# First raw-Bass version of the group-normalised gated 3x3 convolution block: five hand-synchronised engine programs with split-fp16 matmuls

A Trainium2 kernel in raw Bass, reviewed for correctness before it was run.

## The reference

~~~python
import numpy as np
import jax
import jax.numpy as jnp
def _softmax(x, axis=-1):
    return jax.nn.softmax(x, axis=axis)
def _gelu(x):
    return jax.nn.gelu(x, approximate=True)
def _silu(x):
    return jax.nn.silu(x)
def _sigmoid(x):
    return jax.nn.sigmoid(x)
def _layernorm(x, axis=-1, eps=1e-5):
    m = jnp.mean(x, axis=axis, keepdims=True)
    v = jnp.var(x, axis=axis, keepdims=True)
    return (x - m) / jnp.sqrt(v + eps)
def _scatter_add(tgt, idx, src, axis=0):
    return tgt.at[idx].add(src)
def _segment_sum(src, seg, n):
    return jax.ops.segment_sum(src, seg, n)
kernel_name = 'mk_conv_preact_d1_conv_nchw256_3f8388'
def setup_inputs(seed: int = 0):
    np.random.seed(seed)
    _w = jnp.asarray
    def _rec_inputs():
        import jax
        import jax.numpy as jnp
        _gk = jax.random.key(seed)
        x = 7.22e-05 + 1 * jax.random.normal(jax.random.fold_in(_gk, 1), (8, 256, 64, 64), jnp.float32)
        return x
    x = _rec_inputs()
    def _L0_conv_setup():
        import jax, jax.numpy as jnp
        import numpy as np
        K = 3
        def _extract_patches(x):
            b, n, h, w = x.shape
            xp = jnp.pad(x, ((0, 0), (0, 0), (1, 1), (1, 1)))
            slices = [xp[:, :, i:i + h, j:j + w] for i in range(K) for j in range(K)]
            return jnp.stack(slices, axis=2)
        def _conv3x3(x, w, b):
            y = jax.lax.conv_general_dilated(x, w, window_strides=(1, 1), padding=((1, 1), (1, 1)), dimension_numbers=('NCHW', 'OIHW', 'NCHW'))
            return y + b[None, :, None, None]
        key = jax.random.key(seed)
        ks = jax.random.split(key, 6)
        b, n, h, w = (8, 256, 64, 64)
        cout, r = (256, 4)
        cm = n // r
        s = lambda fan: 1.0 / np.sqrt(fan)
        return {'x': jax.random.normal(ks[0], (b, n, h, w), jnp.float32), 'w_c1': jax.random.normal(ks[1], (cm, n), jnp.float32) * s(n), 'b_c1': jnp.zeros((cm,), jnp.float32), 'w_c2': jax.random.normal(ks[2], (n, cm), jnp.float32) * s(cm), 'b_c2': jnp.zeros((n,), jnp.float32), 'w_d1': jax.random.normal(ks[3], (cm, n, 3, 3), jnp.float32) * s(n * 9), 'b_d1': jnp.zeros((cm,), jnp.float32), 'w_d2': jax.random.normal(ks[4], (K * K, cm), jnp.float32) * s(cm), 'b_d2': jnp.zeros((K * K,), jnp.float32), 'W': jax.random.normal(ks[5], (cout, n, K * K), jnp.float32) * s(n * K * K)}
    _L0_conv_all = _L0_conv_setup()
    _L0_conv_in = {k: v for k, v in _L0_conv_all.items() if k in ('w_c1', 'b_c1', 'w_c2', 'b_c2', 'w_d1', 'b_d1', 'w_d2', 'b_d2', 'W', )}
    del _L0_conv_all
    return {
        "x": x,
        "L0_conv_w_c1": _L0_conv_in["w_c1"],
        "L0_conv_b_c1": _L0_conv_in["b_c1"],
        "L0_conv_w_c2": _L0_conv_in["w_c2"],
        "L0_conv_b_c2": _L0_conv_in["b_c2"],
        "L0_conv_w_d1": _L0_conv_in["w_d1"],
        "L0_conv_b_d1": _L0_conv_in["b_d1"],
        "L0_conv_w_d2": _L0_conv_in["w_d2"],
        "L0_conv_b_d2": _L0_conv_in["b_d2"],
        "L0_conv_W": _L0_conv_in["W"],
    }
def reference(x, L0_conv_w_c1, L0_conv_b_c1, L0_conv_w_c2, L0_conv_b_c2, L0_conv_w_d1, L0_conv_b_d1, L0_conv_w_d2, L0_conv_b_d2, L0_conv_W):
    import jax
    import jax.numpy as jnp
    def _L0_conv_ref(x, w_c1, b_c1, w_c2, b_c2, w_d1, b_d1, w_d2, b_d2, W):
        import jax, jax.numpy as jnp
        import numpy as np
        K = 3
        def _extract_patches(x):
            b, n, h, w = x.shape
            xp = jnp.pad(x, ((0, 0), (0, 0), (1, 1), (1, 1)))
            slices = [xp[:, :, i:i + h, j:j + w] for i in range(K) for j in range(K)]
            return jnp.stack(slices, axis=2)
        def _conv3x3(x, w, b):
            y = jax.lax.conv_general_dilated(x, w, window_strides=(1, 1), padding=((1, 1), (1, 1)), dimension_numbers=('NCHW', 'OIHW', 'NCHW'))
            return y + b[None, :, None, None]
        yc = jax.nn.relu(jnp.einsum('bnhw,mn->bmhw', x, w_c1) + b_c1[None, :, None, None])
        c = jnp.einsum('bmhw,nm->bnhw', yc, w_c2) + b_c2[None, :, None, None]
        yd = jax.nn.relu(_conv3x3(x, w_d1, b_d1))
        d = jnp.einsum('bmhw,km->bkhw', yd, w_d2) + b_d2[None, :, None, None]
        patches = _extract_patches(x)
        attn = 1.0 + jnp.tanh(d[:, None, :, :, :] + c[:, :, None, :, :])
        out = jnp.einsum('bnkhw,onk->bohw', patches * attn, W)
        return out
    def _gn(v, G=32, eps=1e-5):
        B_, C_, H_, W_ = v.shape
        g = v.reshape(B_, G, C_ // G, H_, W_)
        m = jnp.mean(g, axis=(2, 3, 4), keepdims=True)
        s = jnp.var(g, axis=(2, 3, 4), keepdims=True)
        return ((g - m) / jnp.sqrt(s + eps)).reshape(v.shape)
    def _ln_c(v, eps=1e-6):
        m = jnp.mean(v, axis=1, keepdims=True)
        s = jnp.var(v, axis=1, keepdims=True)
        return (v - m) / jnp.sqrt(s + eps)
    def _ln_t(v, eps=1e-5):
        m = jnp.mean(v, axis=-1, keepdims=True)
        s = jnp.var(v, axis=-1, keepdims=True)
        return (v - m) / jnp.sqrt(s + eps)
    def _to_tokens(v):
        B_, C_, H_, W_ = v.shape
        return v.reshape(B_, C_, H_ * W_).transpose(0, 2, 1)
    def _from_tokens(t, like):
        B_, C_, H_, W_ = like.shape
        return t.transpose(0, 2, 1).reshape(B_, C_, H_, W_)
    x = x + _L0_conv_ref(_gn(x), L0_conv_w_c1, L0_conv_b_c1, L0_conv_w_c2, L0_conv_b_c2, L0_conv_w_d1, L0_conv_b_d1, L0_conv_w_d2, L0_conv_b_d2, L0_conv_W)
    return x
_drawn_inputs = setup_inputs
def setup_inputs(seed=0):
    import zlib
    import numpy as np
    out = dict(_drawn_inputs(seed))
    spreads = {'L0_conv_b_c1': (0.0, 0.1),
     'L0_conv_b_c2': (0.0, 0.1),
     'L0_conv_b_d1': (0.0, 0.302),
     'L0_conv_b_d2': (0.0, 0.1)}
    factors = {}
    for name, (base, spread) in spreads.items():
        noise = np.random.default_rng([zlib.crc32(name.encode()), seed]).standard_normal(out[name].shape)
        drawn = base * np.exp(spread * noise) if base else spread * noise
        out[name] = jnp.asarray(drawn.astype(out[name].dtype))
    for name, factor in factors.items():
        out[name] = (out[name] * factor).astype(out[name].dtype)
    return out
~~~

## The kernel

A first version; none has passed the check yet.

The kernel computes x + conv(gn(x)), with a gate 1 + tanh(c + d) on each channel and tap, for eight 256x64x64 images. Weights and activations are split into high and low fp16 parts so that three fast matmuls stand in for one fp32 product. The scores for successive taps are accumulated in place in PSUM through difference selectors. Loads, statistics, the hidden convolution and the gated convolution of neighbouring row pairs overlap through counting semaphores. VectorE and TensorE compute the group statistics, GpSimd takes the weight maxima across partitions and the power for the inverse root, and Newton's step refines that root.

~~~python
from contextlib import ExitStack
import concourse.bass as bass
from concourse import mybir
F32 = mybir.dt.float32
F16 = mybir.dt.float16
BF16 = mybir.dt.bfloat16
I32 = mybir.dt.int32
ALU = mybir.AluOpType
ACT = mybir.ActivationFunctionType
AX = mybir.AxisListType
P = 128
TAPS = 9
GROUP = 8
X_SCALE = 128.0
W_TOP = 2.0 ** 14
W_TINY = 1e-30
EPS = 1e-5
D_ROWS = 73
LEAD = 3
CONV_SLOTS = 7
def build(nc, x, w_d1, w_c1, w_out, w_s0, w_d2, vecs, delta, group_avg, out):
    B, C, R, COLS = x.shape
    H = C // P
    M = w_d1.shape[-1]
    BR = 512 // COLS
    N = BR * COLS
    PAIRS = R // (2 * BR)
    PR = 2 * BR
    SR, SC = PR + 2, COLS + 2
    STEPS = 2 * TAPS
    IMG = PAIRS * STEPS
    CHUNKS = H * R * COLS // 512
    assert H == 2 and M == 64 and N == 512 and IMG % 4 == 0 and PAIRS == 4
    x_v = x.rearrange("b (h p) (q r) c -> b q p h (r c)", p=P, q=PAIRS)
    out_v = out.rearrange("b (h p) (q r) c -> b q p h (r c)", p=P, q=PAIRS)
    with ExitStack() as ctx:
        def sb(name, shape, dt=F32):
            return ctx.enter_context(nc.sbuf_tensor(name, shape, dt))
        def ps(name, shape):
            return ctx.enter_context(nc.psum_tensor(name, shape, F32))
        def sem(name):
            return ctx.enter_context(nc.semaphore(name))
        xraw = sb("xraw", [P, 2, H, R * COLS])
        xn = sb("xn", [P, PAIRS, H, SR, SC])
        xh = sb("xh", [P, 2, H, SR, SC], F16)
        xl = sb("xl", [P, 2, H, SR, SC], F16)
        wh = sb("wh", [P, H, TAPS, C], F16)
        wl = sb("wl", [P, H, TAPS, C], F16)
        wdh = sb("wdh", [P, H, TAPS, M], F16)
        wdl = sb("wdl", [P, H, TAPS, M], F16)
        wch = sb("wch", [P, H, M], F16)
        wcl = sb("wcl", [P, H, M], F16)
        ws0 = sb("ws0", [P, 2, C])
        wd2 = sb("wd2", [P, 2, D_ROWS])
        dsel16 = sb("dsel16", [D_ROWS, TAPS - 1, P], F16)
        dsel = sb("dsel", [D_ROWS, TAPS - 1, P], BF16)
        gavg = sb("gavg", [P, P])
        vec = sb("vec", [P, 6])
        tbias = sb("tbias", [P, H])
        wmax = sb("wmax", [P, 3])
        wmaxall = sb("wmaxall", [P, 3])
        wexp = sb("wexp", [P, 3])
        wtmp = sb("wtmp", [P, 3])
        wscale = sb("wscale", [P, 3])
        wdescale = sb("wdescale", [P, 3])
        yscale = sb("yscale", [P, 2])
        bnst = sb("bnst", [P, H, CHUNKS // H, 6])
        chan = sb("chan", [P, H, 2])
        gmean = sb("gmean", [P, H])
        gdev = sb("gdev", [P, H])
        gdev2 = sb("gdev2", [P, H])
        gsq = sb("gsq", [P, H])
        gvar = sb("gvar", [P, H])
        ghalf = sb("ghalf", [P, H])
        grs = sb("grs", [P, H])
        gn1 = sb("gn1", [P, H])
        gn2 = sb("gn2", [P, H])
        gn3 = sb("gn3", [P, H])
        rstd = sb("rstd", [P, H])
        y = sb("y", [P, 2, N])
        dsb = sb("dsb", [D_ROWS, 2, N])
        dres = sb("dres", [D_ROWS, 2, N])
        dpart = sb("dpart", [D_ROWS, 2, 2, N], BF16)
        t = sb("t", [P, 2, H, N])
        u = sb("u", [P, 2, H, N])
        uh = sb("uh", [P, 4, H, N], F16)
        ul = sb("ul", [P, 4, H, N], F16)
        osb = sb("osb", [P, H, 2 * N])
        acc = ps("acc", [P, 2, 2, N])
        sc = ps("sc", [P, H, N])
        yp = ps("yp", [P, 2, N])
        spare = xraw[:, 1, :, :].rearrange("p h n -> p (h n)")
        nW, nD, nC = H * TAPS * C, H * TAPS * M, H * M
        wf = [spare[:, 0:nD], spare[:, nD:nD + nC], spare[:, nD + nC:nD + nC + nW]]
        w_hi = [wdh[:].rearrange("p h k m -> p (h k m)"), wch[:].rearrange("p h m -> p (h m)"),
                wh[:].rearrange("p h k m -> p (h k m)")]
        w_lo = [wdl[:].rearrange("p h k m -> p (h k m)"), wcl[:].rearrange("p h m -> p (h m)"),
                wl[:].rearrange("p h k m -> p (h k m)")]
        x_loaded = [sem(f"x_loaded{q}") for q in range(PAIRS)]
        w_loaded = [sem(f"w_loaded{n}") for n in range(3)]
        c_loaded = sem("c_loaded")
        zeroed = sem("zeroed")
        wmax_done = sem("wmax_done")
        wred_done = sem("wred_done")
        wscale_done = sem("wscale_done")
        whi_done = sem("whi_done")
        wlo_done = sem("wlo_done")
        const_done = sem("const_done")
        chain = sem("chain")
        bn_done = sem("bn_done")
        chan_done = sem("chan_done")
        gmean_done = sem("gmean_done")
        gcopy_done = sem("gcopy_done")
        gdev_done = sem("gdev_done")
        gsq_done = sem("gsq_done")
        gvar_done = sem("gvar_done")
        geps_done = sem("geps_done")
        gpow_done = sem("gpow_done")
        gnewton = sem("gnewton")
        xn_done = sem("xn_done")
        xh_done = sem("xh_done")
        xl_done = sem("xl_done")
        conv_done = sem("conv_done")
        y_done = sem("y_done")
        d_done = sem("d_done")
        dsb_done = sem("dsb_done")
        dstep = sem("dstep")
        dpart_done = sem("dpart_done")
        s_done = sem("s_done")
        t_done = sem("t_done")
        u_done = sem("u_done")
        hi_done = sem("hi_done")
        lo_done = sem("lo_done")
        used = sem("used")
        acc_done = sem("acc_done")
        drained = sem("drained")
        stored = sem("stored")
        U0, HI0, LO0, USED0, DR0, ST0 = 4, 2, 2, 4, 4, 16
        block = ctx.enter_context(nc.Block())
        def pairs_of(q):
            return (1 if q == 0 else 0), (SR - 1 if q == PAIRS - 1 else SR)
        @block.sync
        def _(sp):
            sp.sem_inc(stored, ST0)
            sp.dma_start(wf[0], w_d1.rearrange("p h k m -> p (h k m)")).then_inc(w_loaded[0], 16)
            sp.dma_start(wf[1], w_c1.rearrange("p h m -> p (h m)")).then_inc(w_loaded[1], 16)
            for q in range(PAIRS):
                sp.dma_start(xraw[:, 0, :, q * PR * COLS:(q + 1) * PR * COLS], x_v[0, q]).then_inc(x_loaded[q], 16)
            sp.dma_start(wf[2], w_out.rearrange("p h k m -> p (h k m)")).then_inc(w_loaded[2], 16)
            sp.wait_ge(wlo_done, 3)
            for q in range(PAIRS):
                sp.dma_start(xraw[:, 1, :, q * PR * COLS:(q + 1) * PR * COLS], x_v[1, q]).then_inc(x_loaded[q], 16)
            def image(i, load):
                for q in range(PAIRS):
                    sp.wait_ge(drained, 4 * (PAIRS * i + q) + 4 + DR0)
                    sp.dma_start(out_v[i, q], osb[:]).then_inc(stored, 16)
                    if load:
                        sp.dma_start(xraw[:, i % 2, :, q * PR * COLS:(q + 1) * PR * COLS],
                                     x_v[i + 2, q]).then_inc(x_loaded[q], 16)
            with sp.Fori(0, B - 2) as i:
                image(i, True)
            image(B - 2, False)
            image(B - 1, False)
            sp.wait_ge(stored, 16 * B * PAIRS + ST0)
        @block.gpsimd
        def _(pool):
            nc.gpsimd.memset(ghalf[:], -0.5)
            nc.gpsimd.memset(xn[:], 0.0).then_inc(zeroed, 1)
            for n in range(3):
                pool.wait_ge(wmax_done, n + 1)
                nc.gpsimd.partition_all_reduce(wmaxall[:, n:n + 1], wmax[:, n:n + 1], P,
                                               bass.bass_isa.ReduceOp.max).then_inc(wred_done, 1)
            def root(image):
                pool.wait_ge(geps_done, image + 1)
                nc.gpsimd.tensor_tensor(grs[:], gvar[:], ghalf[:], ALU.pow).then_inc(gpow_done, 1)
            with pool.Fori(0, B) as i:
                root(i)
        @block.scalar
        def _(act):
            act.dma_start(vec[:], vecs).then_inc(c_loaded, 16)
            act.dma_start(gavg[:], group_avg).then_inc(c_loaded, 16)
            act.dma_start(ws0[:], w_s0).then_inc(c_loaded, 16)
            act.dma_start(wd2[:], w_d2).then_inc(c_loaded, 16)
            act.dma_start(dsel16[:], delta).then_inc(c_loaded, 16)
            def weights_high(n):
                act.wait_ge(w_loaded[n], 16)
                act.wait_ge(wscale_done, n + 1)
                nc.scalar.activation(w_hi[n], wf[n], ACT.Copy, scale=wscale[:, n:n + 1]).then_inc(whi_done, 1)
            def tanh(g, l):
                for h in range(H):
                    act.wait_ge(s_done, 2 * g + h + 1)
                    act.wait_ge(u_done, 2 * (g - 2) + h + 1 + U0)
                    nc.scalar.activation(t[:, l % 2, h, :], sc[:, h, :], ACT.Tanh,
                                         bias=tbias[:, h:h + 1]).then_inc(t_done, 1)
            def high(g, l):
                act.wait_ge(u_done, 2 * g + 2 + U0)
                act.wait_ge(used, g - 3 + USED0)
                nc.scalar.activation(uh[:, l % 4, :, :], u[:, l % 2, :, :], ACT.Copy).then_inc(hi_done, 1)
            def x_high(p, q):
                act.wait_ge(xn_done, p + 1)
                nc.scalar.activation(xh[:, q % 2].rearrange("p h r c -> p (h r c)"),
                                     xn[:, q].rearrange("p h r c -> p (h r c)"), ACT.Copy).then_inc(xh_done, 1)
            def hidden(p):
                act.wait_ge(conv_done, p + 1)
                for b in range(2):
                    ins = nc.scalar.activation(y[:, b, :], yp[:, b, :], ACT.Relu,
                                               bias=vec[:, b:b + 1], scale=yscale[:, b:b + 1])
                ins.then_inc(y_done, 1)
            def tap_bias(p):
                act.wait_ge(d_done, p + 1)
                nc.scalar.activation(dsb[:], yp[0:D_ROWS, :, :], ACT.Identity,
                                     bias=vec[0:D_ROWS, 4:5]).then_inc(dsb_done, 1)
            act.wait_ge(c_loaded, 5 * 16)
            act.wait_ge(zeroed, 1)
            weights_high(0)
            weights_high(1)
            x_high(0, 0)
            act.wait_ge(const_done, 1)
            x_high(1, 1)
            weights_high(2)
            hidden(0)
            tap_bias(0)
            def image(i, last):
                for q in range(PAIRS):
                    for e in range(STEPS):
                        l = q * STEPS + e
                        g, p = IMG * i + l, PAIRS * i + q
                        tanh(g, l)
                        if l > 0:
                            high(g - 1, l - 1)
                        if e == 3 and not (last and q >= PAIRS - 2):
                            x_high(p + 2, (q + 2) % PAIRS)
                        if e == 12 and not (last and q == PAIRS - 1):
                            hidden(p + 1)
                        if e == 13 and not (last and q == PAIRS - 1):
                            tap_bias(p + 1)
                high(IMG * i + IMG - 1, IMG - 1)
            with act.Fori(0, B - 1) as i:
                image(i, False)
            image(B - 1, True)
        @block.vector
        def _(dve):
            for s, n in ((u_done, U0), (hi_done, HI0), (lo_done, LO0), (drained, DR0)):
                dve.sem_inc(s, n)
            links = [0]
            def link(ins):
                links[0] += 1
                ins.then_inc(chain, 1)
                dve.wait_ge(chain, links[0])
            def weight_scale(n):
                dve.wait_ge(w_loaded[n], 16)
                nc.vector.tensor_reduce(wmax[:, n:n + 1], wf[n], AX.X, ALU.max,
                                        apply_absolute_value=True).then_inc(wmax_done, 1)
            def weight_scale_2(n):
                dve.wait_ge(wred_done, n + 1)
                c = slice(n, n + 1)
                link(nc.vector.tensor_scalar(wtmp[:, c], wmaxall[:, c], W_TINY, None, ALU.max))
                link(nc.vector.tensor_scalar(wexp[:, c].bitcast(I32), wtmp[:, c].bitcast(I32), 0x7F800000, None,
                                             ALU.bitwise_and))
                link(nc.vector.tensor_scalar(wtmp[:, c], wexp[:, c], 1.0 / W_TOP, None, ALU.mult))
                nc.vector.tensor_scalar(wdescale[:, c], wexp[:, c], 1.0 / (W_TOP * X_SCALE), None, ALU.mult)
                nc.vector.reciprocal(wscale[:, c], wtmp[:, c]).then_inc(wscale_done, 1)
            def weights_low(n):
                dve.wait_ge(whi_done, n + 1)
                dve.wait_ge(wscale_done, n + 1)
                nc.vector.scalar_tensor_tensor(out=w_lo[n], in0=wf[n], scalar=wscale[:, n:n + 1], in1=w_hi[n],
                                               op0=ALU.mult, op1=ALU.subtract).then_inc(wlo_done, 1)
            def stats(image, par, c):
                q, r = divmod(c, CHUNKS // PAIRS)
                h, k = divmod(r, CHUNKS // PAIRS // H)
                n = q * (CHUNKS // PAIRS // H) + k
                if r == 0:
                    dve.wait_ge(x_loaded[q], 16 * image + 16)
                ins = nc.vector.bn_stats(bnst[:, h, n, :], xraw[:, par, h, 512 * n:512 * n + 512])
                if c == CHUNKS - 1:
                    ins.then_inc(bn_done, 1)
            def chan_stats(image):
                dve.wait_ge(bn_done, image + 1)
                for h in range(H):
                    ins = nc.vector.bn_aggr(chan[:, h, :], bnst[:, h].rearrange("p n s -> p (n s)"))
                ins.then_inc(chan_done, 1)
            def group_dev(image):
                dve.wait_ge(gmean_done, image + 1)
                nc.vector.tensor_copy(gmean[:], acc[:, 1, 0, 0:H]).then_inc(gcopy_done, 1)
                dve.wait_ge(gcopy_done, image + 1)
                nc.vector.tensor_tensor(gdev[:], chan[:, :, 0], gmean[:], ALU.subtract).then_inc(gdev_done, 1)
                dve.wait_ge(gdev_done, 2 * image + 1)
                nc.vector.tensor_tensor(gdev2[:], gdev[:], gdev[:], ALU.mult).then_inc(gdev_done, 1)
                dve.wait_ge(gdev_done, 2 * image + 2)
                nc.vector.tensor_tensor(gsq[:], gdev2[:], chan[:, :, 1], ALU.add).then_inc(gsq_done, 1)
            def group_eps(image):
                dve.wait_ge(gvar_done, image + 1)
                nc.vector.tensor_scalar(gvar[:], acc[:, 1, 0, 0:H], EPS, None, ALU.add).then_inc(geps_done, 1)
            def group_root(image):
                dve.wait_ge(gpow_done, image + 1)
                nc.vector.tensor_tensor(gn1[:], grs[:], grs[:], ALU.mult).then_inc(gnewton, 1)
                dve.wait_ge(gnewton, 4 * image + 1)
                nc.vector.tensor_tensor(gn2[:], gn1[:], gvar[:], ALU.mult).then_inc(gnewton, 1)
                dve.wait_ge(gnewton, 4 * image + 2)
                nc.vector.tensor_scalar(gn3[:], gn2[:], -0.5 * X_SCALE, 1.5 * X_SCALE, ALU.mult,
                                        ALU.add).then_inc(gnewton, 1)
                dve.wait_ge(gnewton, 4 * image + 3)
                nc.vector.tensor_tensor(rstd[:], grs[:], gn3[:], ALU.mult).then_inc(gnewton, 1)
            def normalise(image, par, p, q):
                dve.wait_ge(gnewton, 4 * image + 4)
                r0, r1 = pairs_of(q)
                for h in range(H):
                    src = xraw[:, par, h, (q * PR - 1 + r0) * COLS:(q * PR - 1 + r1) * COLS]
                    ins = nc.vector.tensor_scalar(xn[:, q, h, r0:r1, 1:1 + COLS],
                                                  src.rearrange("p (r c) -> p r c", c=COLS),
                                                  gmean[:, h:h + 1], rstd[:, h:h + 1], ALU.subtract, ALU.mult)
                ins.then_inc(xn_done, 1)
            def x_low(p, q):
                dve.wait_ge(xh_done, p + 1)
                nc.vector.tensor_tensor(xl[:, q % 2].rearrange("p h r c -> p (h r c)"),
                                        xn[:, q].rearrange("p h r c -> p (h r c)"),
                                        xh[:, q % 2].rearrange("p h r c -> p (h r c)"),
                                        ALU.subtract).then_inc(xl_done, 1)
            def split_taps(p, q):
                d = dpart[:, q % 2]
                dve.wait_ge(dsb_done, p + 1)
                nc.vector.tensor_copy(d, dsb[:]).then_inc(dstep, 1)
                dve.wait_ge(dstep, 3 * p + 1)
                nc.vector.tensor_tensor(dres[:], dsb[:], d, ALU.subtract).then_inc(dstep, 1)
                dve.wait_ge(dstep, 3 * p + 2)
                nc.vector.tensor_copy(d[0:32 + TAPS], dres[0:32 + TAPS]).then_inc(dstep, 1)
                dve.wait_ge(dstep, 3 * p + 3)
                nc.vector.tensor_tensor(d[0:TAPS], dres[0:TAPS], d[0:TAPS], ALU.subtract).then_inc(dpart_done, 1)
            def gate(g, l):
                q, e = divmod(l, STEPS)
                b, k = divmod(e, TAPS)
                dy, dx = divmod(k, 3)
                dve.wait_ge(hi_done, g - 1 + HI0)
                dve.wait_ge(lo_done, g - 1 + LO0)
                for h in range(H):
                    dve.wait_ge(t_done, 2 * g + h + 1)
                    nc.vector.scalar_tensor_tensor(
                        out=u[:, l % 2, h, :].rearrange("p (r c) -> p r c", c=COLS),
                        in0=t[:, l % 2, h, :].rearrange("p (r c) -> p r c", c=COLS), scalar=1.0,
                        in1=xn[:, q, h, b * BR + dy:b * BR + dy + BR, dx:dx + COLS],
                        op0=ALU.add, op1=ALU.mult).then_inc(u_done, 1)
            def low(g, l):
                dve.wait_ge(hi_done, g + 1 + HI0)
                nc.vector.tensor_tensor(ul[:, l % 4, :, :], u[:, l % 2, :, :], uh[:, l % 4, :, :],
                                        ALU.subtract).then_inc(lo_done, 1)
            def drain(par, n, q, b):
                dve.wait_ge(acc_done, n + 1)
                if b == 0:
                    dve.wait_ge(stored, 8 * n + ST0)
                for m in range(H):
                    a = (q * PR + b * BR) * COLS
                    nc.vector.scalar_tensor_tensor(out=osb[:, m, b * N:(b + 1) * N], in0=acc[:, b, m, :],
                                                   scalar=wdescale[:, 2:3], in1=xraw[:, par, m, a:a + N],
                                                   op0=ALU.mult, op1=ALU.add).then_inc(drained, 1)
            weight_scale(0)
            weight_scale(1)
            weight_scale_2(0)
            weight_scale_2(1)
            dve.wait_ge(c_loaded, 5 * 16)
            for b in range(2):
                for half, n in ((b, 0), (1 - b, 1)):
                    rows = slice(M * half, M * half + M)
                    nc.vector.tensor_copy(yscale[rows, b:b + 1], wdescale[rows, n:n + 1])
            for h in range(H):
                nc.vector.tensor_tensor(tbias[:, h:h + 1], vec[:, 2 + h:3 + h], vec[:, 5:6], ALU.add)
            nc.vector.tensor_copy(dsel[:], dsel16[:]).then_inc(const_done, 1)
            weights_low(0)
            weights_low(1)
            for c in range(CHUNKS):
                stats(0, 0, c)
            chan_stats(0)
            group_dev(0)
            group_eps(0)
            group_root(0)
            dve.wait_ge(zeroed, 1)
            normalise(0, 0, 0, 0)
            x_low(0, 0)
            normalise(0, 0, 1, 1)
            weight_scale(2)
            weight_scale_2(2)
            x_low(1, 1)
            weights_low(2)
            split_taps(0, 0)
            def image(i, last):
                for q in range(PAIRS):
                    p = PAIRS * i + q
                    dve.wait_ge(xn_done, p + 1)
                    for e in range(STEPS):
                        l = q * STEPS + e
                        g = IMG * i + l
                        gate(g, l)
                        if l > 0:
                            low(g - 1, l - 1)
                        if e == 1 and not (last and q >= PAIRS - 2):
                            if q < PAIRS - 2:
                                normalise(i, i % 2, p + 2, q + 2)
                            else:
                                normalise(i + 1, 1 - i % 2, p + 2, q + 2 - PAIRS)
                        if e == 3 and q > 0:
                            drain(i % 2, 2 * p - 1, q - 1, 1)
                        if e == 5 and not (last and q >= PAIRS - 2):
                            x_low(p + 2, (q + 2) % PAIRS)
                        if e == 12:
                            drain(i % 2, 2 * p, q, 0)
                        if e == 14 and not (last and q == PAIRS - 1):
                            split_taps(p + 1, q + 1)
                        if not last:
                            if q == 0 and 1 <= e <= CHUNKS:
                                stats(i + 1, 1 - i % 2, e - 1)
                            if q == 0 and e == STEPS - 1:
                                chan_stats(i + 1)
                            if q == 1 and e == 7:
                                group_dev(i + 1)
                            if q == 1 and e == 10:
                                group_eps(i + 1)
                            if q == 1 and e == 12:
                                group_root(i + 1)
                low(IMG * i + IMG - 1, IMG - 1)
                drain(i % 2, 2 * PAIRS * (i + 1) - 1, PAIRS - 1, 1)
            with dve.Fori(0, B - 1) as i:
                image(i, False)
            image(B - 1, True)
        @block.tensor
        def _(pe):
            pe.sem_inc(used, USED0)
            def scores(g, l, p):
                q, e = divmod(l, STEPS)
                b, k = divmod(e, TAPS)
                if k == 0 and b == 0:
                    pe.wait_ge(y_done, p + 1)
                if k == 1 and b == 0:
                    pe.wait_ge(dpart_done, p + 1)
                for h in range(H):
                    if not (isinstance(g, int) and g == 0):
                        pe.wait_ge(t_done, 2 * (g - 1) + h + 1)
                    if k == 0:
                        ins = nc.tensor.matmul(sc[:, h, :], ws0[:, b, h * P:(h + 1) * P], y[:, b, :],
                                               start=True, stop=True)
                    else:
                        ins = nc.tensor.matmul(sc[:, h, :], dsel[:, k - 1, :], dpart[:, q % 2, b, :],
                                               start=False, stop=True, skip_group_check=True)
                    ins.then_inc(s_done, 1)
            def outputs(g, l, n):
                b, k = divmod(l % STEPS, TAPS)
                pe.wait_ge(lo_done, g + 1 + LO0)
                if k == 0:
                    pe.wait_ge(drained, 2 * (n - 1) + DR0)
                for h in range(H):
                    for m in range(H):
                        cols = slice(m * P, (m + 1) * P)
                        for j, (w, v) in enumerate(((wh, uh), (wh, ul), (wl, uh))):
                            ins = nc.tensor.matmul(acc[:, b, m, :], w[:, h, k, cols], v[:, l % 4, h, :],
                                                   start=(k == 0 and h == 0 and j == 0),
                                                   stop=(k == TAPS - 1 and h == H - 1 and j == 2))
                ins.then_inc(used, 1)
                if k == TAPS - 1:
                    pe.wait_ge(used, g + 1 + USED0)
                    pe.sem_inc(acc_done, 1)
            slots = [(0, h, k, j) for h in range(H) for k in range(TAPS) for j in range(3)]
            slots += [(1, h, TAPS // 2, j) for h in range(H) for j in range(3)]
            def hidden_slots(q, first, count, signal=True):
                for s in range(first, min(first + count, len(slots))):
                    kind, h, k, j = slots[s]
                    dy, dx = divmod(k, 3)
                    x_part = (xh, xl, xh)[j]
                    for b in range(2):
                        half = b if kind == 0 else 1 - b
                        w = ((wdh, wdh, wdl)[j][:, h, k, :], (wch, wch, wcl)[j][:, h, :])[kind]
                        ins = nc.tensor.matmul(
                            yp[M * half:M * half + M, b, :], w,
                            x_part[:, q % 2, h, b * BR + dy:b * BR + dy + BR, dx:dx + COLS],
                            start=(h == 0 and j == 0 and (kind == 1 or k == 0)),
                            stop=(h == H - 1 and j == 2 and (kind == 1 or k == TAPS - 1)))
                    if s == len(slots) - 1:
                        ins.then_inc(conv_done, 1)
            def tap_products(p):
                pe.wait_ge(y_done, p + 1)
                for b in range(2):
                    ins = nc.tensor.matmul(yp[0:D_ROWS, b, :], wd2[:, b, :], y[:, b, :], start=True, stop=True)
                ins.then_inc(d_done, 1)
            def group_mean(image):
                pe.wait_ge(chan_done, image + 1)
                nc.tensor.matmul(acc[:, 1, 0, 0:H], gavg[:], chan[:, :, 0], start=True,
                                 stop=True).then_inc(gmean_done, 1)
            def group_var(image):
                pe.wait_ge(gsq_done, image + 1)
                nc.tensor.matmul(acc[:, 1, 0, 0:H], gavg[:], gsq[:], start=True, stop=True).then_inc(gvar_done, 1)
            pe.wait_ge(c_loaded, 5 * 16)
            group_mean(0)
            group_var(0)
            pe.wait_ge(wlo_done, 2)
            pe.wait_ge(xl_done, 1)
            hidden_slots(0, 0, len(slots))
            tap_products(0)
            pe.wait_ge(const_done, 1)
            for g in range(LEAD):
                scores(g, g, 0)
            pe.wait_ge(wlo_done, 3)
            def image(i, last):
                for q in range(PAIRS):
                    final = last and q == PAIRS - 1
                    for e in range(STEPS):
                        l = q * STEPS + e
                        g, p = IMG * i + l, PAIRS * i + q
                        la = (l + LEAD) % IMG
                        if not (last and l + LEAD >= IMG):
                            scores(g + LEAD, la, p + (1 if e + LEAD >= STEPS else 0))
                        if q == 1 and e == TAPS and not last:
                            pe.wait_ge(geps_done, i + 2)
                        outputs(g, l, 2 * p + e // TAPS)
                        if not final:
                            if e == 0:
                                pe.wait_ge(xl_done, p + 2)
                                pe.wait_ge(dsb_done, p + 1)
                            hidden_slots((q + 1) % PAIRS, e * CONV_SLOTS, CONV_SLOTS)
                            if e == 10:
                                tap_products(p + 1)
                        if q == 1 and not last:
                            if e == 3:
                                pe.wait_ge(drained, 4 * p + DR0)
                                group_mean(i + 1)
                            if e == 6:
                                group_var(i + 1)
            with pe.Fori(0, B - 1) as i:
                image(i, False)
            image(B - 1, True)
_OUT_SHAPE = (8, 256, 64, 64)
def kernel(**inputs):
    import numpy as np
    import concourse.bacc as _bacc
    from concourse import mybir as _mybir
    from concourse.bass_utils import run_bass_kernel_spmd as _run
    a = {k.replace("L0_conv_", ""): np.asarray(v) for k, v in inputs.items()}
    x = a["x"]
    H, M, C = 2, a["w_c1"].shape[0], x.shape[1]
    w_d1 = a["w_d1"].reshape(M, H, P, TAPS).transpose(2, 1, 3, 0)
    w_c1 = a["w_c1"].reshape(M, H, P).transpose(2, 1, 0)
    w_out = a["W"].reshape(C, H, P, TAPS).transpose(2, 1, 3, 0)
    tap0 = np.broadcast_to(a["w_d2"][0][:, None], (M, C))
    w_s0 = np.stack([np.concatenate([tap0, a["w_c2"].T]), np.concatenate([a["w_c2"].T, tap0])], 1)
    w_d2 = np.zeros((P, 2, D_ROWS), np.float32)
    vecs = np.zeros((P, 6), np.float32)
    delta = np.zeros((D_ROWS, TAPS - 1, P), np.float16)
    for r in (0, 32, 64):
        w_d2[0:M, 0, r:r + TAPS] = a["w_d2"].T
        w_d2[M:2 * M, 1, r:r + TAPS] = a["w_d2"].T
        vecs[r:r + TAPS, 4] = a["b_d2"]
        for k in range(TAPS - 1):
            delta[r + k + 1, k] = 1
            delta[r + k, k] = -1
    vecs[:, 0] = np.concatenate([a["b_d1"], a["b_c1"]])
    vecs[:, 1] = np.concatenate([a["b_c1"], a["b_d1"]])
    vecs[:, 2] = a["b_c2"][0:P]
    vecs[:, 3] = a["b_c2"][P:2 * P]
    vecs[:, 5] = a["b_d2"][0]
    group_avg = np.kron(np.eye(P // GROUP, dtype=np.float32), np.full((GROUP, GROUP), 1.0 / GROUP, np.float32))
    nc = _bacc.Bacc("TRN2", target_bir_lowering=False, num_devices=1)
    arrays, args = {}, []
    for name, v in (("x", x), ("w_d1", w_d1), ("w_c1", w_c1), ("w_out", w_out), ("w_s0", w_s0), ("w_d2", w_d2),
                    ("vecs", vecs), ("delta", delta), ("group_avg", group_avg)):
        v = np.ascontiguousarray(v)
        arrays[f"in_{name}_dram"] = v
        args.append(nc.dram_tensor(f"in_{name}_dram", v.shape, _mybir.dt.from_np(v.dtype), kind="ExternalInput").ap())
    args.append(nc.dram_tensor("out_0_dram", _OUT_SHAPE, _mybir.dt.float32, kind="ExternalOutput").ap())
    build(nc, *args)
    r = _run(nc, [arrays], core_ids=[0])
    return r.results[0]["out_0_dram"]
~~~

## The check

The check is the build for the chip, then a run in the instruction-level simulator with its race detector on. The run must end, and the outputs must be finite and agree with the reference within bounds. The ways it can end:

A. it passes
B. a data race: two accesses to the same memory (SBUF, PSUM or DRAM) that nothing orders, a PSUM bank conflict among them
C. a semaphore race: a wait that different increments can meet, or an increment or clear that is not ordered with a wait and can change what the wait sees
D. deadlock or hang: instructions wait on each other for ever, whether the build finds the cycle, the simulator stops, or the run times out
E. NaN or inf turns up in an output or on the way
F. wrong values: finite, but they differ from the reference by more than the check allows
G. a read of memory that was never written or still holds another tile's data, or an access out of bounds
H. the build refuses the kernel: no space, an operand or instruction that the hardware rules do not allow, or a check of the builder such as low-precision accumulation
I. the chip stops the program with an error

## The review, before the run

**Start-up order between VectorE and GpSimd (least trusted).** GpSimd runs two memsets, then `for n in range(3): pool.wait_ge(wmax_done, n + 1)` with an all-reduce each. Only after that does it enter `with pool.Fori(0, B) as i: root(i)`. So the first `gpow_done` needs `wmax_done` at 3.

`wmax_done` rises only in `weight_scale(n)`, once per call. The VectorE order is:
- `weight_scale(0)`, `weight_scale(1)`: `wmax_done` = 2.
- `weight_scale_2(0)`, `weight_scale_2(1)`: these need `wred_done` 1 and 2, which GpSimd supplies.
- constants, `weights_low(0)`, `weights_low(1)`, 16 `stats`, `chan_stats(0)`, `group_dev(0)`, `group_eps(0)`: `geps_done` = 1.
- `group_root(0)`: `dve.wait_ge(gpow_done, image + 1)`, that is 1.
- only later, after two `normalise` calls and `x_low(0, 0)`, `weight_scale(2)`, which would bring `wmax_done` to 3.

GpSimd stands at n = 2 waiting for `wmax_done >= 3`. VectorE stands in `group_root(0)` waiting for `gpow_done >= 1`. Each needs the other's later instruction, and nothing else increments either semaphore. ScalarE then waits on `xn_done`, TensorE on `xl_done`, and SP on `wlo_done >= 3`. No image is ever normalised.

**Second doubt: same-engine read after write.** `weight_scale_2(1)` writes `wdescale[:, 1:2]` after its last `link`. The `yscale` copies read that column with only a `c_loaded` wait between. The Trainium skill's VectorE page says program order alone does not make such a read safe. A reciprocal and one copy lie between, which removes the hazard in its measurement, but a strict detector could object, and this runs before the hang. Column 0 is covered by the later links, and column 2 by the `wscale_done` wait in `weights_low(2)`.

**Steady state, checked and sound.**
- `t`: `tanh` waits `2 * (g - 2) + h + 1 + U0`, so the gate two steps earlier is done.
- `u`: `gate` waits for high and low of g - 2. `uh`/`ul`: `high` waits `used >= g - 3 + USED0`, so outputs of g - 4 are done, and `low` follows `high`.
- `sc`: TensorE waits for the previous tanh per half, and ScalarE waits `s_done`.
- `acc`: `drained >= 2 * (n - 1) + DR0` frees the buffer of n - 2. The borrowed bank for `group_mean` waits `4 * p + DR0`, and `outputs` at tap 9 waits `geps_done`.
- `yp`: the next convolution waits `dsb_done`; `tap_products` waits `y_done`.
- `osb`: `stored >= 8 * n + ST0` at b = 0 means every earlier store landed.
- `xraw`: a reload waits for the pair's four drains. The halo read by the next `normalise` came earlier.
- `x_loaded[q]`: a new load starts only after the previous image's value was consumed by `stats`.
- `c_loaded`: only the full 80 is awaited.
- The hidden convolution takes 60 slots at 7 per step, so it ends at step 8, before `tap_products` at step 10.

**Space and shapes.** PSUM is 4 + 2 + 2 = 8 banks. SBUF comes to about 211.8 kB per partition against roughly 213.0 kB usable: tight, but it fits. The staged weights take 5888 of 8192 floats in `xraw[:, 1]`. Each matmul writes one bank, and each DVE instruction has at most one PSUM input.

**Numerics.** Power-of-two weight scaling, two fp16 parts for the weights and activations, and three bf16 parts for the tap scores leave small error. Zero borders of `xn` are never overwritten.

A 1%, B 14%, C 2%, D 73%, E 1%, F 2%, G 1%, H 5%, I 1%.

Forecast: D

## The result

The version failed with a data race.

~~~text
RaceCondition: Single-core race (core 0)
READ(wdescale) without proper synchronization with prior op WRITE(wdescale) which is DVE instruction #11, but this READ is only synchronized with DVE instructions through #10.
Prior Instruction I-2500 : DVE TensorScalarPtr wait:S[chain]>=6 out=[dt.float32@wdescale_set+1:[[3, 128], [1, 1]]] in=[dt.float32@wexp_set+1:[[3, 128], [1, 1]], 0.000000476837158203125] op0=AluOpType.mult reverse0=False op1=AluOpType.bypass reverse1=False apply_transpose=False is_tensor_scalar_addr=False is_scalar_tensor_tensor=False is_tensor_tensor_scan=False negate_second_output=False 
Current Instruction I-2504 : DVE TensorCopy out=[dt.float32@yscale_set+128:[[2, 64], [1, 1]]] in=[dt.float32@wdescale_set+193:[[3, 64], [1, 1]]] 
~~~

## The repair

A later version passed the same check. Against the failing version:

~~~diff
--- before.py
+++ after.py
@@ -166,14 +166,18 @@
         def _(pool):
             nc.gpsimd.memset(ghalf[:], -0.5)
             nc.gpsimd.memset(xn[:], 0.0).then_inc(zeroed, 1)
-            for n in range(3):
+            def tensor_max(n):
                 pool.wait_ge(wmax_done, n + 1)
                 nc.gpsimd.partition_all_reduce(wmaxall[:, n:n + 1], wmax[:, n:n + 1], P,
                                                bass.bass_isa.ReduceOp.max).then_inc(wred_done, 1)
             def root(image):
                 pool.wait_ge(geps_done, image + 1)
                 nc.gpsimd.tensor_tensor(grs[:], gvar[:], ghalf[:], ALU.pow).then_inc(gpow_done, 1)
-            with pool.Fori(0, B) as i:
+            tensor_max(0)
+            tensor_max(1)
+            root(0)
+            tensor_max(2)
+            with pool.Fori(1, B) as i:
                 root(i)
         @block.scalar
         def _(act):
@@ -258,7 +262,7 @@
                 link(nc.vector.tensor_scalar(wexp[:, c].bitcast(I32), wtmp[:, c].bitcast(I32), 0x7F800000, None,
                                              ALU.bitwise_and))
                 link(nc.vector.tensor_scalar(wtmp[:, c], wexp[:, c], 1.0 / W_TOP, None, ALU.mult))
-                nc.vector.tensor_scalar(wdescale[:, c], wexp[:, c], 1.0 / (W_TOP * X_SCALE), None, ALU.mult)
+                link(nc.vector.tensor_scalar(wdescale[:, c], wexp[:, c], 1.0 / (W_TOP * X_SCALE), None, ALU.mult))
                 nc.vector.reciprocal(wscale[:, c], wtmp[:, c]).then_inc(wscale_done, 1)
             def weights_low(n):
                 dve.wait_ge(whi_done, n + 1)
@@ -275,7 +279,6 @@
                 if c == CHUNKS - 1:
                     ins.then_inc(bn_done, 1)
             def chan_stats(image):
-                dve.wait_ge(bn_done, image + 1)
                 for h in range(H):
                     ins = nc.vector.bn_aggr(chan[:, h, :], bnst[:, h].rearrange("p n s -> p (n s)"))
                 ins.then_inc(chan_done, 1)
@@ -368,6 +371,7 @@
             weights_low(1)
             for c in range(CHUNKS):
                 stats(0, 0, c)
+            dve.wait_ge(bn_done, 1)
             chan_stats(0)
             group_dev(0)
             group_eps(0)
@@ -388,6 +392,8 @@
                     for e in range(STEPS):
                         l = q * STEPS + e
                         g = IMG * i + l
+                        if q == 0 and e == STEPS - 1 and not last:
+                            dve.wait_ge(bn_done, i + 2)
                         gate(g, l)
                         if l > 0:
                             low(g - 1, l - 1)
@@ -395,7 +401,7 @@
                             if q < PAIRS - 2:
                                 normalise(i, i % 2, p + 2, q + 2)
                             else:
-                                normalise(i + 1, 1 - i % 2, p + 2, q + 2 - PAIRS)
+                                normalise(i + 1, (i + 1) % 2, p + 2, q + 2 - PAIRS)
                         if e == 3 and q > 0:
                             drain(i % 2, 2 * p - 1, q - 1, 1)
                         if e == 5 and not (last and q >= PAIRS - 2):
@@ -406,7 +412,7 @@
                             split_taps(p + 1, q + 1)
                         if not last:
                             if q == 0 and 1 <= e <= CHUNKS:
-                                stats(i + 1, 1 - i % 2, e - 1)
+                                stats(i + 1, (i + 1) % 2, e - 1)
                             if q == 0 and e == STEPS - 1:
                                 chan_stats(i + 1)
                             if q == 1 and e == 7:
~~~

## Which parts matter

Each of these was run through the same check:

- the repair without its part at lines 398 to 409 (from `normalise(i + 1, 1 - i % 2, p + 2, q + 2 - PAIRS)`) of the failing version: passed the check
- only the part of the repair at lines 169 to 169 (from `for n in range(3):`) of the failing version: deadlocked ("DeadlockException: Deadlock detected! / simulate(): machine quiescent with 27 timeline(s) still parked — deadlock: /   core 0 I-197: parked on SemWait { wait: SyncWait { sync_type: semaphore, id: 123, ant_name: Some("geps_done"), wait_mode: sem_ge_reg, wait_value: None, wait_reg: Some("Pool_tmp_194") }, receive_overhead_ns: 35 }")
- only the part of the repair at lines 261 to 278 (from `nc.vector.tensor_scalar(wdescale[:, c], wexp[:, c], 1.0 / (W_TOP * X_S`) of the failing version: failed with a data race ("RaceCondition: Single-core race (core 0) / READ(bnst) without proper synchronization with prior op WRITE(bnst) which is DVE instruction #22, but this READ is only synchronized with DVE instructions through #12. / Prior Instruction I-2519 : DVE BNStats wait:S[x_loaded0]>=16 out=[dt.float32@bnst_set:[[96, 128], [1, 6]]] in=[dt.float32@xraw_set:[[16384, 128], [1, 512]]] ")
- the repair without its part at lines 176 to 176 (from `with pool.Fori(0, B) as i:`) of the failing version: deadlocked ("DeadlockException: Deadlock detected! / simulate(): machine quiescent with 27 timeline(s) still parked — deadlock: /   core 0 I-197: parked on SemWait { wait: SyncWait { sync_type: semaphore, id: 123, ant_name: Some("geps_done"), wait_mode: sem_ge_reg, wait_value: None, wait_reg: Some("Pool_tmp_194") }, receive_overhead_ns: 35 }")
- the repair without its part at lines 371 to 371 (from `chan_stats(0)`) of the failing version: failed with a data race ("RaceCondition: Single-core race (core 0) / READ(bnst) without proper synchronization with prior op WRITE(bnst) which is DVE instruction #22, but this READ is only synchronized with DVE instructions through #12. / Prior Instruction I-2521 : DVE BNStats wait:S[x_loaded0]>=16 out=[dt.float32@bnst_set:[[96, 128], [1, 6]]] in=[dt.float32@xraw_set:[[16384, 128], [1, 512]]] ")
- the repair without its part at lines 391 to 391 (from `gate(g, l)`) of the failing version: failed with a data race ("RaceCondition: Single-core race (core 0) / READ(bnst) without proper synchronization with prior op WRITE(bnst) which is DVE instruction #140, but this READ is only synchronized with DVE instructions through #139. / Prior Instruction I-3061 : DVE BNStats out=[dt.float32@bnst_set+90:[[96, 128], [1, 6]]] in=[dt.float32@xraw_set:R[DVE_tmp_3066][[16384, 128], [1, 512]]]  update:S[bn_done]++1")

## Why

The fault is a missing wait on VectorE between two of its own instructions. `weight_scale_2` orders its first three operations through `link(...)`, which increments `chain` and waits for it. The fourth is bare: `nc.vector.tensor_scalar(wdescale[:, c], wexp[:, c], 1.0 / (W_TOP * X_SCALE), None, ALU.mult)`. The `reciprocal` after it increments `wscale_done`, but VectorE does not wait for that before the next reader.

Count the VectorE operations, leaving out waits and semaphore increments. Two `tensor_reduce` are #1 and #2. `weight_scale_2(0)` is #3 to #7. In `weight_scale_2(1)` the three links are #8, #9 and #10, the `wdescale` write is #11 and the reciprocal is #12. The sixth link waits `chain` >= 6, the wait printed on the prior instruction. It proves #10 complete and nothing later.

Next comes `dve.wait_ge(c_loaded, 5 * 16)`, which concerns only ScalarE's constant loads. Then the `yscale` copies start.
- The first copy (b = 0, n = 0) reads column 0, written by #6, which `chain` covers.
- The second (b = 0, half = 1, n = 1) reads column 1 of partitions 64 to 127. It starts at offset 64 * 3 + 1 = 193, the printed `wdescale_set+193`; its output offset is 64 * 2 = 128.
- Column 1 was written by #11, while the reader is synchronised only through #10.

The repairing line is `link(nc.vector.tensor_scalar(wdescale[:, c], ...))`. VectorE now waits for #11 before the reciprocal and everything after it. This is a real ordering, so it cures the race rather than silencing the check. No run applied that line alone. The run of lines 261 to 278 holds it together with the removal of the `bn_done` wait from `chan_stats`. It got past the `yscale` copies and failed on `bnst`. There #22 is the first `bn_stats`: four copies, two `tbias` adds, the `dsel` copy and two `weights_low` follow #12. That second race comes from the removed wait.

The two added `bn_done` waits replace the removed one. Leaving out either gives a `bnst` race. By the code the old wait, directly before `bn_aggr`, ordered the same accesses, so the move has nothing to do with this failure. No run keeps the old wait with the rest of the repair. The change from `1 - i % 2` to `(i + 1) % 2` is not needed: the repair without it passed.

The GpSimd lines answer a second fault, by code order.
- GpSimd must finish `for n in range(3):`, whose last trip waits `wmax_done` >= 3, before the loop that reaches `root(0)`.
- VectorE waits for `gpow_done` >= 1 in `group_root(0)`, before `weight_scale(2)` supplies the third `wmax_done`.

So GpSimd waits for VectorE and VectorE for GpSimd. The race stands earlier in VectorE's program and is reported first. The repair puts `root(0)` between `tensor_max(1)` and `tensor_max(2)`.

The two deadlocked runs do not show this cycle. Each leaves `tensor_max` defined but never called, so `wred_done` never rises and GpSimd parks on `geps_done`. The run of lines 261 to 278 kept the original three-trip loop with this race cured, but it stopped at the `bnst` race in `chan_stats(0)`, before `group_root(0)`, so no run reached the cycle.

## On a chip

The Trainium skill's VectorE page says that program order does not make a same-engine read after write safe, but that one intervening VectorE operation removed the stale read in its measurement. Here the reciprocal and one copy stand between write and read, so harm from this race is not shown; a stale read would give `yscale` a never-written value. The code-order deadlock behind it would hang on a chip as well, by the code alone (not run).

## The review in hindsight

The review named the failing pair of accesses but chose another letter. Its second doubt says that `weight_scale_2(1)` "writes `wdescale[:, 1:2]` after its last `link`" and that the copies read it "with only a `c_loaded` wait between". That is the reported race.

Its clause "which removes the hazard in its measurement, but a strict detector could object, and this runs before the hang" is right as far as it goes; what went wrong is the weight given to it. The check runs a race detector, so the chip measurement was no reason to expect a pass there, yet the review gave 14% to a fault it had itself placed first in time. The author's own `link` on the three operations before, with its wait on `chain`, was a sign that same-engine order needs a completed wait here. Nothing between #11 and the second copy provided one.

The deadlock argument agrees with the code, and the repair reorders exactly those GpSimd calls. It comes later in VectorE's program, so it could not be the first failure.

## What to carry to other kernels

In raw code, off TensorE, pair every same-engine read with a wait or an explicit drain that covers its writer. A chain of linked operations proves nothing about an unlinked one after its last link, and an increment nobody has waited for orders nothing. A few instructions in between may make the read come out right on a chip, but the race detector rejected it here. When two faults are found, place both in program order before saying which is reported first. When a wait moves out of a helper, check every call site: leaving either replacement out brought a race.
